# A change to a kernel

A Trainium2 kernel in Tile. Each change is traced through the code before it is run; then its result is given, and at the end why.

## The inputs

From the reference program:

~~~python
kernel_name = 'mk_seq_preln_d2_jaxref_r8_10c911'
~~~

The reference program's inputs, by name, type and shape:

~~~text
L0_attn_x: float32 [16, 512, 128]
L0_attn_Wq: float32 [128, 128]
L0_attn_Wk: float32 [128, 128]
L0_attn_Wv: float32 [128, 128]
L0_ffn_w_gate: int32 [384, 128]
L0_ffn_w_up: int32 [384, 128]
L0_ffn_w_down: int32 [128, 384]
L1_attn_mask: int32 [2, 256]
L1_attn_Wq: float32 [128, 128]
L1_attn_Wk: float32 [128, 128]
L1_attn_Wv: float32 [128, 128]
L1_attn_gq: float32 [8]
L1_attn_bq: float32 [8]
L1_attn_gk: float32 [8]
L1_attn_bk: float32 [8]
L1_attn_Wo: float32 [128, 128]
L1_attn_bo: float32 [128]
L1_ffn_norm_w: float32 [128]
L1_ffn_router_w: float32 [128, 8]
L1_ffn_w1: float32 [8, 128, 256]
L1_ffn_w3: float32 [8, 128, 256]
L1_ffn_w2: float32 [8, 256, 128]
~~~

## The kernel

This version passes the check below. Parts that the changes do not touch are left out, as marked.

~~~python
import math
from contextlib import ExitStack
from functools import partial
import concourse.bass as bass
import concourse.tile as tile
from concourse import mybir
from concourse.masks import make_identity
from concourse._compat import with_exitstack
F32 = mybir.dt.float32
I32 = mybir.dt.int32
BF16 = mybir.dt.bfloat16
F32R = mybir.dt.float32r
AF = mybir.ActivationFunctionType
ALU = mybir.AluOpType
AX = mybir.AxisListType
P = 128
H = 16
HD = 8
G = 4
SL = H // G
PAIRS = ((0, 1), (2, 3))
W = 32
QD = 4 * (HD - 1)
VW = 168
STEPS = 2 * 4
LAG = STEPS + 1
PERIOD = SL * STEPS
BEHIND = PERIOD + 40
PARTS = (1, 2, 4, 5)
RANKS = ("second", "first", "second_max", "second_mask", "second_end", "first_end", "times_v")
HELD = 2
NEG = -(2.0 ** 100)
LOWEST = -3.0e38
LN_EPS = 1e-5
RMS_EPS = 1e-6
TOPK_EPS = 1e-9
LOOPS = 2
TOP_K = 2
REST = 4
GROUPS = (2, 4, 4, 2, 2)
ALL = 2
class InOrder:
    def __init__(self, tc, engine):
        self.tc, self.engine, self.last = tc, engine, None
    def __getattr__(self, name):
        method = getattr(self.engine, name)
        def call(*args, **kwargs):
            ins = method(*args, **kwargs)
            if self.last is not None:
                self.tc.add_manual_dep(
                    ins.ins, self.last.ins.name,
                    mybir.DependencyInfo(mybir.DependencyClass.NoSync, mybir.DependencyReason.DATA), reason="order",
                )
            self.last = ins
            return ins
        return call
@with_exitstack
def kernel_body(
    ctx: ExitStack,
    tc: tile.TileContext,
    x: bass.AP,
    a0_wq: bass.AP,
    a0_wk: bass.AP,
    a0_wv: bass.AP,
    f0_gate: bass.AP,
    f0_up: bass.AP,
    f0_down: bass.AP,
    a1_wq: bass.AP,
    a1_wk: bass.AP,
    a1_wv: bass.AP,
    a1_gq: bass.AP,
    a1_bq: bass.AP,
    a1_gk: bass.AP,
    a1_bk: bass.AP,
    a1_wo: bass.AP,
    a1_bo: bass.AP,
    f1_norm: bass.AP,
    f1_router: bass.AP,
# ... lines 79 to 82 left out
):
    nc = tc.nc
    B, S, D = x.shape
    NT = S // P
    HID = f0_gate.shape[0]
    NHC = HID // P
    E, _, F = f1_w1.shape
    NFC = F // P
    assert D == P and S == 512 and NT == 4 and NFC == 2
    const = ctx.enter_context(tc.tile_pool(name="const", bufs=1))
    wpool = ctx.enter_context(tc.tile_pool(name="wpool", bufs=1))
    pads = ctx.enter_context(tc.tile_pool(name="pads", bufs=1))
    xs = ctx.enter_context(tc.tile_pool(name="xs", bufs=2))
    work = ctx.enter_context(tc.tile_pool(name="work", bufs=2))
    small = ctx.enter_context(tc.tile_pool(name="small", bufs=2))
    dram = ctx.enter_context(tc.tile_pool(name="dram", bufs=1, space=bass.MemoryType.DRAM))
    ps_w = ctx.enter_context(tc.tile_pool(name="ps_w", bufs=6, space=bass.MemoryType.PSUM))
    ps_a = ctx.enter_context(tc.tile_pool(name="ps_a", bufs=2, space=bass.MemoryType.PSUM))
    def bank(name):
        return ps_w.tile([P, 512], F32, tag="bank", name=name)
    def acc_tile(name):
        return ps_a.tile([P, 512], F32, tag="acc", name=name)
    ident = const.tile([P, P], F32, name="ident")
    make_identity(nc, ident)
    mhalf = const.tile([P, NT], F32, name="mhalf")
    nc.gpsimd.memset(mhalf, -0.5)
    ones_r = const.tile([P, P], F32R, name="ones_r")
    nc.gpsimd.memset(ones_r.bitcast(F32), 1.0)
    ident_r = const.tile([P, P], F32R, name="ident_r")
    nc.vector.tensor_copy(ident_r, ident)
    ident_b = const.tile([P, P], BF16, name="ident_b")
    nc.vector.tensor_copy(ident_b, ident)
    later_f = work.tile([P, P], F32, tag="xn", name="later_f")
    nc.gpsimd.memset(later_f, 0.0)
    nc.gpsimd.affine_select(
        out=later_f, in_=later_f, pattern=[[-1, P]],
        compare_op=ALU.is_ge, fill=NEG, base=0, channel_multiplier=1,
    )
    mask = const.tile([P, S], BF16, name="mask")
# ... lines 122 to 124 left out
    tri = const.tile([P, P], F32, name="tri")
    nc.gpsimd.memset(tri, 1.0)
    nc.gpsimd.affine_select(
        out=tri, in_=tri, pattern=[[1, P]], compare_op=ALU.is_gt, fill=0.0, base=0, channel_multiplier=-1,
    )
    MAXB = max(GROUPS) * NT
    MAXT = TOP_K * MAXB + E - 1
    goes_on = const.tile([P, E, MAXB], F32, name="goes_on")
    nc.gpsimd.memset(goes_on, 1.0)
    nc.gpsimd.memset(goes_on[:, :, 0:1], 0.0)
    count_i = const.tile([1, MAXT], I32, name="count_i")
    nc.gpsimd.iota(count_i, pattern=[[1, MAXT]], base=0, channel_multiplier=0)
    count = const.tile([1, MAXT], F32, name="count")
    nc.vector.tensor_copy(count, count_i)
    halves_f = work.tile([P, P], F32, tag="xn", name="halves_f")
# ... lines 140 to 142 left out
    halves = const.tile([P, P], F32R, name="halves")
    nc.vector.tensor_copy(halves, halves_f)
    order = const.tile([P, E], F32, name="order")
# ... lines 146 to 148 left out
    x_first = xs.tile([P, NT, D], F32, tag="x0", name="x0_0")
    nc.sync.dma_start(x_first, x[0].rearrange("(t p) d -> p t d", p=P))
    def row(src, n, name):
        t = const.tile([P, n], F32, name=name)
        nc.scalar.dma_start(t, src.unsqueeze(0).to_broadcast([P, n]))
        return t
    def transposed(dst, blocks):
        for i in range(0, len(blocks), 4):
            part = blocks[i : i + 4]
            pt = bank("pt_w")
            for j, blk in enumerate(part):
                pe.transpose(pt[:, j * P : (j + 1) * P], blk, ident)
            dve.tensor_copy(dst[:, i * P : (i + len(part)) * P], pt[:, : len(part) * P])
            yield 0
    def attn_weights(t, ws, name):
        raw = work.tile([P, 4, D], F32, tag="e_c", name=f"raw_{name}", bufs=3)
        for i, w in enumerate(ws):
            nc.sync.dma_start(raw[:, i, :], w)
        yield from transposed(t, [raw[:, i, :] for i in range(len(ws))])
    def int_weights(t, w, nblk, name):
        raw = work.tile([P, nblk, P], I32, tag="e_c", name=f"rawi_{name}", bufs=3)
        nc.sync.dma_start(raw, w)
        yield 0
        fl = work.tile([P, nblk, P], F32, tag="e_c", name=f"rawf_{name}", bufs=3)
        dve.tensor_copy(fl, raw)
        dve.tensor_scalar(fl, fl, 1.0 / 127.0, None, ALU.mult)
        yield 0
        yield from transposed(t, [fl[:, i, :] for i in range(nblk)])
    w0T = wpool.tile([P, 3 * D], F32, name="wT_a0")
    for _ in attn_weights(w0T, [a0_wq, a0_wk, a0_wv], "a0"):
        pass
    wgT = wpool.tile([P, NHC * P], F32, name="wT_gate")
    wuT = wpool.tile([P, NHC * P], F32, name="wT_up")
    wdT = wpool.tile([P, NHC * P], F32, name="wT_down")
    w1T = wpool.tile([P, 4 * D], F32, name="wT_a1")
    def later_weights():
        yield from int_weights(wgT, f0_gate.rearrange("(c p) d -> p c d", p=P), NHC, "gate")
        yield from int_weights(wuT, f0_up.rearrange("(c p) d -> p c d", p=P), NHC, "up")
        yield from int_weights(wdT, f0_down.rearrange("d (c h) -> d c h", h=P), NHC, "down")
        yield from attn_weights(w1T, [a1_wq, a1_wk, a1_wv, a1_wo], "a1")
        w1_heads = w1T[:, : 2 * D].rearrange("p (h d) -> p h d", d=HD)
        w1_mean = small.tile([P, 2 * H], F32, tag="wmean", name="w1_mean", bufs=1)
        dve.tensor_reduce(w1_mean, w1_heads, AX.X, ALU.add)
        dve.scalar_tensor_tensor(
            w1_heads, w1_mean.unsqueeze(2).to_broadcast([P, 2 * H, HD]), -1.0 / HD, w1_heads, ALU.mult, ALU.add
        )
        yield 0
        for i, (g, b) in enumerate(((a1_gq, a1_bq), (a1_gk, a1_bk))):
            for dst, src in ((gains, g), (shifts, b)):
                r = row(src, HD, f"row_{i}_{dst is gains}")
                yield 0
                dve.tensor_copy(dst[:, i], r.unsqueeze(1).to_broadcast([P, H, HD]))
    bo_r = row(a1_bo, D, "bo_r")
    norm_r = row(f1_norm, D, "norm_r")
    gains = const.tile([P, 2, H, HD], F32, name="gains")
    shifts = const.tile([P, 2, H, HD], F32, name="shifts")
    router_sb = wpool.tile([P, E], F32, name="router_sb")
    nc.scalar.dma_start(router_sb, f1_router)
    WC = 2 * F + NFC * D
    wcat = dram.tile([E, P, WC], F32, name="wcat")
    sent = [dram.tile([MAXT * P, D], F32, name=f"sent{i}") for i in range(2)]
    back = [dram.tile([MAXT * P, D], F32, name=f"back{i}") for i in range(2)]
    def prepare_experts():
        nc.sync.dma_start(wcat[:, :, 0:F], f1_w1)
        nc.sync.dma_start(wcat[:, :, F : 2 * F], f1_w3)
        for c in range(NFC):
            nc.sync.dma_start(
                wcat[:, :, 2 * F + c * D : 2 * F + (c + 1) * D], f1_w2[:, c * P : (c + 1) * P, :]
            )
        zero = work.tile([P, 4, D], F32, tag="gath", name="zero", bufs=1)
        nc.vector.memset(zero, 0.0)
        for t in sent:
            for i in range(0, MAXT, 4):
                n = min(4, MAXT - i)
                nc.sync.dma_start(t[i * P : (i + n) * P, :].rearrange("(i p) d -> p i d", p=P), zero[:, :n, :])
    nkeep = [dram.tile([P, NT, D], F32, name=f"nkeep{b}") for b in range(B)]
    zkeep = [dram.tile([P, NT, D], F32, name=f"zkeep{b}") for b in range(B)]
    xkeep = [dram.tile([P, NT, D], F32, name=f"xkeep{b}") for b in range(B)]
    mps = [pads.tile([P, NT * G, W], F32, name=f"mpad{k}") for k in range(2)]
    for t in mps:
        nc.gpsimd.memset(t, 0.0)
    qk_pads = [pads.tile([P, 2, NT, H, W], F32, name=f"qk{i}") for i in range(2)]
    nc.gpsimd.memset(qk_pads[1][:, 0, :, :, QD:], 0.0)
    nc.gpsimd.memset(qk_pads[1][:, 1, :, :, QD:], 1.0)
    v_pads = [[pads.tile([P, NT, VW], F32, name=f"vpad{i}_{j}") for j in range(2)] for i in range(2)]
# ... lines 234 to 238 left out
    def rest(n=REST):
        for _ in range(n):
            yield 0
    def rsqrt(dst, src, eps):
        pool.tensor_scalar(dst, src, eps, None, ALU.add)
        pool.tensor_tensor(dst, dst, mhalf, ALU.pow)
    def layernorm(src, name, xn=None, tag="xn", bufs=2):
        st = small.tile([P, NT, 6], F32, tag="st", name=f"st_{name}")
        mv = small.tile([P, NT, 2], F32, tag="mv", name=f"mv_{name}")
# ... lines 248 to 254 left out
        rs = small.tile([P, NT], F32, tag="rs", name=f"rs_{name}")
        rsqrt(rs, mv[:, :, 1], LN_EPS)
        yield from rest(2)
        off = small.tile([P, NT], F32, tag="off", name=f"off_{name}")
        dve.scalar_tensor_tensor(off, mv[:, :, 0], -1.0, rs, ALU.mult, ALU.mult)
        yield 0
        if xn is None:
            xn = work.tile([P, NT, D], F32, tag=tag, name=f"{tag}_{name}", bufs=bufs)
# ... lines 263 to 269 left out
    def feature_major(src, name, tag, then=0, bufs=1):
        pt = bank(f"pt_{name}")
        for t in range(NT):
            pe.transpose(pt[:, t * P : (t + 1) * P], src[:, t, :], ident)
        xT = work.tile([P, S], F32, tag=tag, name=f"{tag}_{name}", bufs=bufs)
        act.copy(xT, pt)
        yield then
        return xT
    def project(xT, wT, i, name):
        out = bank(f"p{'qkv'[i]}_{name}")
        for t in range(NT):
            pe.matmul(
                out[:, t * P : (t + 1) * P], xT[:, t * P : (t + 1) * P], wT[:, i * D : (i + 1) * D],
                start=True, stop=True,
            )
        return out
    def put_v(v, vp):
        act.copy(
            vp[:, :, : H * (HD + 1)].rearrange("p t (h w) -> p t h w", w=HD + 1)[:, :, :, :HD],
            v.rearrange("p (t h d) -> p t h d", t=NT, d=HD),
        )
    def put_half(src, qk, i, low):
        n = src.shape[-1]
        cols = qk[:, i, :, :, : 4 * n].rearrange("p t h (a d c) -> p (t h) a d c", a=2, c=2)
        if i == 0:
            v = src.unsqueeze(3).to_broadcast([P, NT * H, n, 2])
            hi, lo = cols[:, :, 0], cols[:, :, 1]
        else:
            v = src.unsqueeze(2).to_broadcast([P, NT * H, 2, n])
            hi, lo = cols[:, :, :, :, 0], cols[:, :, :, :, 1]
        if low:
            dve.tensor_tensor(lo.bitcast(F32R), v, hi, ALU.subtract)
        else:
            act.copy(hi.bitcast(F32R), v)
    def flip(dst, src, stop=True):
        pe.matmul(dst, src.rearrange("p g w -> p (g w)").bitcast(F32R), ident_r, start=True, stop=stop)
    def by_head(bank_):
        return bank_.rearrange("p (r d) -> p r d", d=HD)
    def rsqrt_newton(y, x, n, name):
        t = small.tile([P, n], F32, tag="nwt", name=f"nwt_{name}", bufs=1)
        dve.tensor_scalar(t.bitcast(I32), x.bitcast(I32), 1, None, ALU.logical_shift_right)
        dve.tensor_scalar(y.bitcast(I32), t.bitcast(I32), -1.0, float(0x5F3759DF), ALU.mult, ALU.add)
        for _ in range(3):
            dve.scalar_tensor_tensor(t, x, -0.5, y, ALU.mult, ALU.mult)
            dve.tensor_tensor(t, t, y, ALU.mult)
            dve.scalar_tensor_tensor(y, t, 1.5, y, ALU.add, ALU.mult)
            yield 0
    plan, begins = {}, {}
    groups, x2s = {}, {}
    turned = {"a": 0, "c": 0}
    def at(slot, part, do, rank):
        plan.setdefault((slot, part), []).append((rank, do))
    def begin(slot, part, steps, end=None, n=None):
        begins.setdefault((slot, part), []).append((steps, end, n))
    def after(later, earlier):
        tc.add_manual_dep(
            later.ins, earlier.ins.name,
            mybir.DependencyInfo(mybir.DependencyClass.Sync, mybir.DependencyReason.DATA), reason="rows",
        )
    def attention(base, qk, vp, mp, o, causal, scale, stream, name):
        qkT, qmT, mx, acc, es, s1, s2 = {}, {}, {}, {}, {}, {}, {}
        part = 3 if causal else 0
        def turn(s):
            qkT[s] = work.tile([P, 2, S], F32R, tag=f"qkT_{stream}", name=f"qkT_{name}_{s}", bufs=3)
            for i in range(2):
                yield 0
                pt = bank(f"pqk_{name}_{s}_{i}")
                for t in range(NT):
                    flip(pt[:, t * P : (t + 1) * P], qk[:, i, t, s * G : (s + 1) * G])
                act.copy(qkT[s][:, i], pt)
            turned[stream] += 1
        def second(s, i):
            c, hs = i // 2, PAIRS[i % 2]
            q0 = c * P if causal else 0
            sc = s2[s, i] = [bank(f"s2_{name}_{s}_{i}_{j}")[:, : S - q0] for j in range(2)]
            for j, g in enumerate(hs):
                pe.matmul(
                    sc[j], qkT[s][g * W : (g + 1) * W, 1, c * P : (c + 1) * P],
                    qkT[s][g * W : (g + 1) * W, 0, q0:], start=True, stop=False,
                )
        def first(s, i):
            if i == 0:
                mx[s] = small.tile([P, NT, G], F32, tag=f"mx_{stream}", name=f"mx_{name}_{s}")
            t, hs = i // 2, PAIRS[i % 2]
            n = (t + 1) * P if causal else S
            sc = s1[s, i] = [bank(f"s1_{name}_{s}_{i}_{j}")[:, :n] for j in range(2)]
            for j, g in enumerate(hs):
                pe.matmul(
                    sc[j], qkT[s][g * W : (g + 1) * W, 0, t * P : (t + 1) * P],
                    qkT[s][g * W : (g + 1) * W, 1, :n], start=True, stop=True,
                )
        def second_max(s, i):
            for sc, g in zip(s2[s, i], PAIRS[i % 2]):
                pe.matmul(
                    sc, halves[g * W : (g + 1) * W, :], qmT[s][g * W : (g + 1) * W, :], start=False, stop=True
                )
        def second_mask(s, i):
            for sc in s2[s, i]:
                pe.matmul(sc[:, :P], later, ident_b, start=False, stop=True)
        def second_end(s, i):
            c, hs = i // 2, PAIRS[i % 2]
            sc = s2.pop((s, i))
            e = work.tile([P, 2, S], F32, tag=f"e_{stream}", name=f"e_{name}_{s}_{i}", bufs=3)
            for j, g in enumerate(hs):
                es[s, c, g] = e[:, j, : sc[j].shape[-1]]
                act.activation(es[s, c, g], sc[j], AF.Exp, scale=scale)
        def first_end(s, i):
            for g, sc in zip(PAIRS[i % 2], s1.pop((s, i))):
                top = mx[s][:, i // 2, g : g + 1]
                if causal:
                    n = sc.shape[-1]
                    masked = work.tile([P, S], F32, tag="masked", name=f"masked_{name}_{s}_{i}_{g}", bufs=1)
                    dve.tensor_tensor_reduce(
                        masked[:, :n], sc, mask[:, S - n :], 1.0, LOWEST, ALU.add, ALU.max, top
                    )
                else:
                    dve.tensor_reduce(top, sc, AX.X, ALU.max)
        def maxima(s):
            yield 0
            mxf = mx.pop(s).rearrange("p t g -> p (t g)")
            w = QD + 2 if causal else 0
            dve.tensor_scalar(mp[:, :, w].bitcast(F32R), mxf, -1.0, None, ALU.mult)
            dve.scalar_tensor_tensor(
                mp[:, :, w + 1].bitcast(F32R), mxf, -1.0, mp[:, :, w], ALU.mult, ALU.subtract
            )
            yield from rest(3)
            pm = bank(f"pm_{name}_{s}")
            for t in range(NT):
                block = slice(t * P, (t + 1) * P)
                flip(pm[:, block], mp[:, t * G : (t + 1) * G, :], stop=not causal)
                if causal:
                    pe.matmul(pm[:, block], ident_r, qkT[s][:, 0, block], start=False, stop=True)
            if causal:
                act.copy(qkT[s][:, 0], pm)
                return
            qmT[s] = work.tile([P, S], F32R, tag=f"qmT_{stream}", name=f"qmT_{name}_{s}")
            act.copy(qmT[s], pm)
        def times_v(s, c):
            if c == 0:
                acc[s] = acc_tile(f"acc_{name}_{s}")
            q0 = c * P if causal else 0
            for g in range(G):
                v0 = (s * G + g) * (HD + 1)
                pe.matmul(
                    acc[s][g * W : (g + 1) * W, q0:], vp[:, c, v0 : v0 + W], es.pop((s, c, g)),
                    start=(c == 0), stop=(c == NT - 1),
                )
        def finish(s):
            yield 0
            oT = work.tile([P, S], F32, tag=f"oT_{stream}", name=f"oT_{name}_{s}", bufs=1)
            act.copy(oT, acc.pop(s))
            yield from rest(4)
            po = bank(f"po_{name}_{s}")
            for t in range(NT):
                pe.transpose(po[:, t * P : (t + 1) * P], oT[:, t * P : (t + 1) * P], ident)
            heads = po.rearrange("p (t g w) -> p (t g) w", g=G, w=W)
            rden = small.tile([P, NT * G], F32, tag=f"rden_{stream}", name=f"rden_{name}_{s}")
            dve.reciprocal(rden, heads[:, :, HD])
            dve.tensor_tensor(
                o()[:, :, s * G * HD : (s + 1) * G * HD].rearrange("p t (g d) -> p t g d", d=HD),
                heads[:, :, :HD].rearrange("p (t g) d -> p t g d", g=G),
                rden.rearrange("p (t g) -> p t g", g=G).unsqueeze(3).to_broadcast([P, NT, G, HD]),
                ALU.mult,
            )
        for s in range(SL):
            b0 = base + STEPS * s
            begin(b0 - 2, 0, turn(s))
            for i in range(STEPS):
                passes = [(second, b0 + LAG + i), (first, b0 + i)]
                passes += [(second_mask if causal else second_max, b0 + LAG + i)]
                passes += [(second_end, b0 + LAG + i), (first_end, b0 + i)]
                for do, slot in passes:
                    at(slot, part, partial(do, s, i), RANKS.index(do.__name__))
                if i % 2:
                    slot = b0 + LAG + i + (1 if causal else 0)
                    at(slot, 5, partial(times_v, s, i // 2), RANKS.index("times_v"))
            begin(b0 + STEPS - 1, part + 1, maxima(s))
            begin(b0 + LAG + STEPS + (1 if causal else 0), 0, finish(s))
    def front(b):
        base = PERIOD * b
        qk, vp = qk_pads[0], v_pads[0][b % 2]
        t = {} if b else {"x": x_first}
        def load():
            yield 0
            if not t:
                t["x"] = xs.tile([P, NT, D], F32, tag="x0", name=f"x0_{b}")
                nc.sync.dma_start(t["x"], x[b].rearrange("(t p) d -> p t d", p=P))
        def heads():
            yield 0
            xn, _, _ = yield from layernorm(t["x"], f"a{b}")
            xT = yield from feature_major(xn, f"a{b}", then=1, tag="xT_a", bufs=1)
            assert turned["a"] == SL * b
            q = by_head(project(xT, w0T, 0, f"a{b}"))
            put_half(q, qk, 0, False)
            yield 0
            put_half(q, qk, 0, True)
            k = by_head(project(xT, w0T, 1, f"a{b}"))
            put_half(k, qk, 1, False)
            yield -1
            put_half(k, qk, 1, True)
            put_v(project(xT, w0T, 2, f"a{b}"), vp)
            t["ready"] = True
        def o():
            if "o" not in t:
                t["o"] = work.tile([P, NT, D], F32, tag="o_a", name=f"o_a{b}", bufs=1)
            return t["o"]
        def forward():
            yield 0
            x1 = xs.tile([P, NT, D], F32, tag="x1", name=f"x1_{b}", bufs=1)
            pool.tensor_tensor(x1, t["x"], o(), ALU.add)
            yield from rest(3)
            xn, _, _ = yield from layernorm(x1, f"f{b}")
            xT = yield from feature_major(xn, f"f{b}", then=1, tag="xT_fc", bufs=1)
            hT = work.tile([P, 4, S], F32, tag="big", name=f"hT_{b}", bufs=1)
            for c in range(NHC):
                g = bank(f"fg_{b}_{c}")
                pe.matmul(g, wgT[:, c * P : (c + 1) * P], xT, start=True, stop=True)
                th = work.tile([P, S], F32, tag="th", name=f"th_{b}_{c}")
                act.activation(th, g, AF.Tanh, scale=0.5)
                yield 0
                u = bank(f"fu_{b}_{c}")
                pe.matmul(u, wuT[:, c * P : (c + 1) * P], xT, start=True, stop=True)
                dve.scalar_tensor_tensor(th, th, 1.0, g, ALU.add, ALU.mult)
                yield -1
                dve.tensor_tensor(hT[:, c, :], th, u, ALU.mult)
                yield 1
            po = bank(f"fo_{b}")
            for k in range(NT):
                for c in range(NHC):
                    pe.matmul(
                        po[:, k * P : (k + 1) * P], hT[:, c, k * P : (k + 1) * P],
                        wdT[:, c * P : (c + 1) * P], start=(c == 0), stop=(c == NHC - 1),
                    )
                yield 0 if k + 1 < NT else -1
            x2 = xs.tile([P, NT, D], F32, tag="x2", name=f"x2_{b}")
            dve.scalar_tensor_tensor(
                x2.rearrange("p t d -> p (t d)"), po, 0.5, x1.rearrange("p t d -> p (t d)"),
                ALU.mult, ALU.add,
            )
            x2s[b] = x2
        begin(base - 18, 0, load())
        begin(base - 13, 0, heads(), base - 3, 15)
        attention(base, qk, vp, mps[0], o, False, 1.0 / math.sqrt(D), "a", f"a{b}")
        begin(base + PERIOD + LAG + 2, 0, forward(), base + PERIOD + LAG + 16, 25)
    def middle(b):
        base = PERIOD * b + BEHIND
        qk, vp = qk_pads[1], v_pads[1][b % 2]
        t = {}
        def heads():
            yield 0
            xn, _, _ = yield from layernorm(x2s[b], f"c{b}")
            xT = yield from feature_major(xn, f"c{b}", tag="xT_fc", bufs=1)
            n = NT * H
            both = work.tile([P, 2, 2, n, HD], F32, tag="big", name=f"both_c{b}", bufs=1)
            sq, rows = both[:, 0], both[:, 1]
            for i in range(2):
                pj = project(xT, w1T, i, f"c{b}")
                act.activation(sq[:, i], by_head(pj), AF.Square)
                act.copy(rows[:, i], by_head(pj))
                yield 0
            put_v(project(xT, w1T, 2, f"c{b}"), vp)
            var = small.tile([P, 2 * n], F32, tag="lnv", name=f"lnv_c{b}", bufs=1)
            dve.tensor_reduce(var, sq.rearrange("p i r d -> p (i r) d"), AX.X, ALU.add)
            dve.tensor_scalar(var, var, 1.0 / HD, LN_EPS, ALU.mult, ALU.add)
            yield 0
            rs = small.tile([P, 2 * n], F32, tag="lnr", name=f"lnr_c{b}", bufs=1)
            yield from rsqrt_newton(rs, var, 2 * n, f"c{b}")
            assert turned["c"] == SL * b
            for i in (1, 0):
                dve.tensor_tensor(
                    rows[:, i], rows[:, i], rs[:, i * n : (i + 1) * n].unsqueeze(2).to_broadcast([P, n, HD]), ALU.mult
                )
                if i:
                    put_half(rows[:, 1, :, : HD - 1], qk, 1, False)
                yield 0
            q, kept = (v.rearrange("p (t h) d -> p t (h d)", t=NT) for v in (rows[:, 0], sq[:, 0]))
            gq, gk, bq, bk = (
                v[:, i].rearrange("p h d -> p (h d)").unsqueeze(1).to_broadcast([P, NT, D]) for v in (gains, shifts) for i in range(2)
            )
            pool.tensor_tensor(q, q, gq, ALU.mult)
            yield 0
            pool.tensor_tensor(q, q, bq, ALU.add)
            yield 0
            put_half(rows[:, 1, :, : HD - 1], qk, 1, True)
            pool.tensor_tensor(kept, q, bk, ALU.mult)
            yield from rest(2)
            shift = var[:, :n]
            dve.tensor_reduce(shift, sq[:, 0], AX.X, ALU.add)
            yield 0
            dve.tensor_tensor(q, q, gk, ALU.mult)
            q = sq[:, 1, :, : HD - 1]
            dve.tensor_tensor(
                q, rows[:, 0, :, : HD - 1], rows[:, 0, :, HD - 1 :].to_broadcast([P, n, HD - 1]), ALU.subtract
            )
            put_half(q, qk, 0, False)
            yield 0
            ends = qk[:, 0].rearrange("p t h w -> p (t h) w")
            dve.tensor_copy(ends[:, :, QD].bitcast(F32R), shift)
            dve.tensor_tensor(ends[:, :, QD + 1].bitcast(F32R), shift, ends[:, :, QD], ALU.subtract)
            yield 0
            put_half(q, qk, 0, True)
            t["ready"] = True
        def o():
            if "o" not in t:
                t["o"] = work.tile([P, NT, D], F32, tag="o_c", name=f"o_c{b}", bufs=1)
            return t["o"]
        def close():
            yield 0
            x2 = x2s.pop(b)
            pool.tensor_tensor(x2, x2, bo_r.unsqueeze(1).to_broadcast([P, NT, D]), ALU.add)
            yield 0
            oT = yield from feature_major(o(), f"o{b}", tag="xT_om", bufs=1)
            po = bank(f"ao_{b}")
            for k in range(NT):
                pe.matmul(
                    po[:, k * P : (k + 1) * P], oT[:, k * P : (k + 1) * P], w1T[:, 3 * D : 4 * D],
                    start=True, stop=True,
                )
            x3 = xs.tile([P, NT, D], F32, tag="x3", name=f"x3_{b}", bufs=1)
            dve.tensor_tensor(
                x3.rearrange("p t d -> p (t d)"), po, x2.rearrange("p t d -> p (t d)"), ALU.add
            )
            nc.sync.dma_start(xkeep[b], x3)
            yield 0
            if b >= B - ALL:
                z, mv, rs = yield from layernorm(x3, f"m{b}", tag="qmT_a")
                ss = small.tile([P, NT], F32, tag="ss", name=f"ss_m{b}")
                pool.tensor_tensor(ss, rs, rs, ALU.mult)
                pool.tensor_tensor(ss, ss, mv[:, :, 1], ALU.mult)
                yield 0
                yield from all_experts(b, z, ss)
                return
            i = next(i for i in range(len(GROUPS)) if b < sum(GROUPS[: i + 1]))
            if i not in groups:
                groups[i] = Group(i)
            z, mv, rs = yield from layernorm(x3, f"m{b}", x3)
            nc.sync.dma_start(zkeep[b], z)
            ss = small.tile([P, NT], F32, tag="ss", name=f"ss_m{b}")
            pool.tensor_tensor(ss, rs, rs, ALU.mult)
            pool.tensor_tensor(ss, ss, mv[:, :, 1], ALU.mult)
            zn = yield from normed(z, ss, f"m{b}_0", z)
            nc.sync.dma_start(nkeep[b], zn)
            yield from route(zn, groups[i], b - groups[i].first, f"m{b}_0", tag="xT_om", bufs=1)
            if b == sum(GROUPS[: i + 1]) - 1:
                running.append(i)
        begin(base - 13, 0, heads(), base - 3, 24)
        attention(base, qk, vp, mps[1], o, True, 1.0, "c", f"c{b}")
        start = base + PERIOD + LAG + 2
        if b < B - ALL:
            begin(start, 0, close(), start + 20, 26)
        else:
            begin(start, 0, close())
    class Group:
        def __init__(self, i):
            self.i = i
            self.first = sum(GROUPS[:i])
            self.n = GROUPS[i]
            self.blocks = self.n * NT
            self.tiles = TOP_K * self.blocks + E - 1
            self.loop(0)
        def loop(self, k):
            name = f"{self.i}_{k}"
            nb = self.blocks
            self.chosen = small.tile([P, TOP_K, E, MAXB], F32, tag="chosen", name=f"chosen_{name}")[:, :, :, :nb]
            self.cw = small.tile([P, TOP_K, MAXB], F32, tag="cw", name=f"cw_{name}", bufs=3)[:, :, :nb]
    class Unsorted:
        def __init__(self, name):
            self.chosen = small.tile([P, TOP_K, E, NT], F32, tag="chosen_u", name=f"chosen_{name}", bufs=1)
            self.cw = small.tile([P, TOP_K, NT], F32, tag="cw_u", name=f"cw_{name}", bufs=1)
        def weights(self):
            for i in range(TOP_K):
                dve.tensor_tensor(
                    self.chosen[:, i], self.chosen[:, i], self.cw[:, i].unsqueeze(1).to_broadcast([P, E, NT]), ALU.mult
                )
            dve.tensor_tensor(self.chosen[:, 0], self.chosen[:, 0], self.chosen[:, 1], ALU.add)
            return self.chosen[:, 0]
    def all_experts(b, z, ss):
        def fetch(e):
            w = work.tile([P, 2, S], F32R, tag="qkT_a", name=f"w_{name}_{e}", bufs=3)
            ws[e] = w.rearrange("p i s -> p (i s)").bitcast(F32)[:, :WC]
            nc.sync.dma_start(ws[e], wcat[e])
        def down(e):
            py = bank(f"py_{name}_{e}")
            for t in range(NT):
                for c in range(NFC):
                    pe.matmul(
                        py[:, t * P : (t + 1) * P], hs[e][:, c, t * P : (t + 1) * P],
                        ws[e][:, 2 * F + c * D : 2 * F + (c + 1) * D], start=(c == 0), stop=(c == NFC - 1),
                    )
            return py
        def add(e, py):
            for t in range(NT):
                dve.scalar_tensor_tensor(
                    z[:, t, :], py[:, t * P : (t + 1) * P], cw[:, e, t : t + 1], z[:, t, :], ALU.mult, ALU.add
                )
        for loop in range(LOOPS):
            name = f"u{b}_{loop}"
            ws, hs = {}, {}
            for e in range(2):
                fetch(e)
            if loop:
                ss = small.tile([P, NT], F32, tag="ss", name=f"ss_{name}")
                sq = work.tile([P, D], F32, tag="th", name=f"zsq_{name}")
                for t in range(NT):
                    act.activation(sq, z[:, t, :], AF.Square, accum_out=ss[:, t : t + 1])
                yield 0
                pool.tensor_scalar(ss, ss, 1.0 / D, None, ALU.mult)
            zn = yield from normed(z, ss, name)
            choice = Unsorted(name)
            zT = yield from route(zn, choice, 0, name, tag="oT_a", bufs=1)
            cw = choice.weights()
            yield 1
            u = py = None
            for e in range(E):
                hs[e] = work.tile([P, NFC, S], F32, tag="e_a", name=f"h_{name}_{e}", bufs=3)
                for c in range(NFC):
                    if u is not None:
                        dve.tensor_tensor(h, h, u, ALU.mult)
                    if py is not None:
                        add(e - 1, py)
                        py = None
                    h = hs[e][:, c]
                    g = bank(f"gg_{name}_{e}_{c}")
                    pe.matmul(g, ws[e][:, c * P : (c + 1) * P], zT, start=True, stop=True)
                    act.activation(h, g, AF.Tanh, scale=0.5)
                    yield 0
                    dve.scalar_tensor_tensor(h, h, 1.0, g, ALU.add, ALU.mult)
                    u = bank(f"gu_{name}_{e}_{c}")
                    pe.matmul(u, ws[e][:, F + c * P : F + (c + 1) * P], zT, start=True, stop=True)
                    if c == 0 and e:
                        yield 1
                        py = down(e - 1)
                        if e + 1 < E:
                            fetch(e + 1)
                        yield -1
                    else:
                        yield 0 if e + 1 < E or c == 0 else -1
            dve.tensor_tensor(h, h, u, ALU.mult)
            yield 0
# ... lines 709 to 713 left out
        xold = work.tile([P, NT, D], F32, tag="o_a", name=f"xold_u{b}", bufs=1)
# ... lines 715 to 719 left out
    def normed(z, ss, name, zn=None):
        rsqrt(ss, ss, RMS_EPS)
        yield from rest(2)
        if zn is None:
            zn = work.tile([P, NT, D], F32, tag="zn", name=f"zn_{name}", bufs=1)
        for t in range(NT):
            dve.scalar_tensor_tensor(
                zn[:, t, :], z[:, t, :], ss[:, t : t + 1], norm_r, ALU.mult, ALU.mult
            )
            if t % 2:
                yield 0
        return zn
    def route(zn, grp, k, name, **place):
        zT = yield from feature_major(zn, name, **place)
        n = NT * E
        pl = bank(f"pl_{name}")
        for t in range(NT):
            pe.matmul(
                pl[:, t * E : (t + 1) * E], zT[:, t * P : (t + 1) * P], router_sb, start=True, stop=True
            )
        logits = pl[:, :n].rearrange("p (t e) -> p t e", e=E)
        stat = small.tile([P, 2, NT], F32, tag="stat", name=f"stat_{name}")
        dve.tensor_reduce(stat[:, 0], logits, AX.X, ALU.max)
        sc = small.tile([P, NT, E], F32, tag="score", name=f"score_{name}")
        dve.tensor_tensor(sc, logits, stat[:, 0].unsqueeze(2).to_broadcast([P, NT, E]), ALU.subtract)
        yield 0
        act.activation(sc, sc, AF.Exp)
        yield 0
        tot = small.tile([P, NT], F32, tag="tot", name=f"tot_{name}")
        dve.tensor_reduce(tot, sc, AX.X, ALU.add)
        dve.reciprocal(tot, tot)
        dve.tensor_tensor(sc, sc, tot.unsqueeze(2).to_broadcast([P, NT, E]), ALU.mult)
        yield 0
        place = small.tile([P, NT], F32, tag="place", name=f"place_{name}")
        for i in range(TOP_K):
            key = small.tile([P, NT, E], F32, tag="key", name=f"key_{name}_{i}")
            dst = grp.chosen[:, i, :, k * NT : (k + 1) * NT].rearrange("p e t -> p t e")
            dve.tensor_reduce(stat[:, i], sc, AX.X, ALU.max)
            dve.tensor_tensor(key, sc, stat[:, i].unsqueeze(2).to_broadcast([P, NT, E]), ALU.is_equal)
            dve.tensor_tensor(key, key, order.unsqueeze(1).to_broadcast([P, NT, E]), ALU.mult)
            dve.tensor_reduce(place, key, AX.X, ALU.max)
            dve.tensor_tensor(dst, key, place.unsqueeze(2).to_broadcast([P, NT, E]), ALU.is_equal)
            if i == 0:
                dve.scalar_tensor_tensor(sc, dst, -2.0, sc, ALU.mult, ALU.add)
            yield 0
        dve.scalar_tensor_tensor(tot, stat[:, 0], TOPK_EPS, stat[:, 1], ALU.add, ALU.add)
        dve.reciprocal(tot, tot)
        dve.scalar_tensor_tensor(
            grp.cw[:, :, k * NT : (k + 1) * NT], stat, 0.5,
            tot.unsqueeze(1).to_broadcast([P, TOP_K, NT]), ALU.mult, ALU.mult,
        )
        yield 0
        return zT
    running = []
    fetched = {loop: [] for loop in range(LOOPS)}
    def dispatch(grp, loop, dst, name):
        nb, n = grp.blocks, E * grp.blocks
        flat = small.tile([P, E * MAXB], F32, tag="flat", name=f"flat_{name}", bufs=1)[:, :n]
# ... lines 778 to 780 left out
        go = small.tile([P, E * MAXB], F32, tag="go", name=f"go_{name}", bufs=1)[:, :n]
# ... lines 782 to 785 left out
        upto = small.tile([P, E * MAXB], F32, tag="upto", name=f"upto_{name}", bufs=1)[:, :n]
# ... lines 787 to 789 left out
        ti = small.tile([P, E], I32, tag="ti", name=f"ti_{name}", bufs=1)
        tl = small.tile([P, 3, E], F32, tag="tl", name=f"tl_{name}", bufs=1)
# ... lines 792 to 806 left out
        picked = small.tile([P, TOP_K, E, MAXB], F32, tag="picked", name=f"picked_{name}", bufs=1)[:, :, :, :nb]
        for i in range(TOP_K):
            dve.tensor_tensor(picked[:, i], grp.chosen[:, i], upto3, ALU.mult)
        placef = small.tile([P, TOP_K, MAXB], F32, tag="placef", name=f"placef_{name}", bufs=1)[:, :, :nb]
        dve.tensor_reduce(placef, picked.rearrange("p k e j -> p k j e"), AX.X, ALU.add)
        places = small.tile([P, TOP_K, MAXB], I32, tag="places", name=f"places_{name}")
# ... lines 813 to 815 left out
        ends = small.tile([1, MAXT, E], F32, tag="ends", name=f"ends_{name}", bufs=1)[:, :nt]
# ... lines 817 to 820 left out
        ef = small.tile([1, MAXT], F32, tag="ef", name=f"ef_{name}", bufs=1)[:, :nt]
        dve.tensor_reduce(ef, ends, AX.X, ALU.add)
        owner = small.tile([1, MAXT], I32, tag="owner", name=f"owner_{name}")
# ... lines 824 to 826 left out
        grp.sends = []
        for k in range(grp.n):
            zn = work.tile([P, NT, D], F32, tag="znl", name=f"znl_{name}_{k}", bufs=1)
            nc.sync.dma_start(zn, nkeep[grp.first + k])
            yield from rest()
            for t in range(NT):
                for i in range(TOP_K):
                    j = k * NT + t
                    ins = pool.indirect_dma_start(
                        out=dst, out_offset=bass.IndirectOffsetOnAxis(ap=places[:, i, j : j + 1], axis=0),
                        in_=zn[:, t, :], in_offset=None,
                    )
                    tc.declare_no_dep(ins.ins, group=key, reason="rows apart")
                    tc.add_to_no_dep_group(key, ins.ins)
                    for load in fetched[loop]:
                        after(ins, load)
                    grp.sends.append(ins)
                    yield 0
        fetched[loop] = []
        grp.places, grp.owner = places, owner
    def tiles(grp, src, dst, loads, name):
        batches = [(q, min(4, grp.tiles - q)) for q in range(0, grp.tiles, 4)]
        def fetch_rows(q, n):
            rows = work.tile([P, 4, D], F32, tag="rows", name=f"rows_{name}_{q}")
            load = nc.sync.dma_start(
                rows[:, :n, :], src[q * P : (q + n) * P, :].rearrange("(i p) d -> p i d", p=P)
            )
            for ins in grp.sends:
                after(load, ins)
            loads.append(load)
            return rows
        def fetch(i):
            w = work.tile([P, WC], F32, tag="w", name=f"w_{name}_{i}", bufs=4)
            e = nc.sync.value_load(grp.owner[0:1, i : i + 1], min_val=0, max_val=E - 1)
            nc.sync.dma_start(w, wcat[bass.ds(e, 1), :, :].rearrange("e p c -> p (e c)"))
            ws[i] = w
# ... lines 863 to 867 left out
        for b, (q, n) in enumerate(batches):
# ... lines 869 to 871 left out
            rT = work.tile([P, S], F32, tag="rT", name=f"rT_{name}_{q}", bufs=1)
# ... lines 873 to 877 left out
            y = work.tile([P, 4, D], F32, tag="y", name=f"y_{name}_{q}", bufs=1)
            hs = []
            for i in range(n + 1):
                if i:
                    g, u = gu[:, :F], gu[:, F : 2 * F]
                    dve.scalar_tensor_tensor(h, h, 1.0, g, ALU.add, ALU.mult)
                    dve.tensor_tensor(h, h, u, ALU.mult)
                    hs.append(h)
                if i < n:
                    gu = bank(f"gu_{name}_{q}_{i}")
# ... lines 888 to 892 left out
                    h = work.tile([P, F], F32, tag="h", name=f"h_{name}_{q}_{i}", bufs=4)
                    act.activation(h, gu[:, :F], AF.Tanh, scale=0.5)
                    yield 0 if i + 1 < n else -1
            for i0 in range(0, n, 2):
                yield 0
# ... lines 898 to 912 left out
    def experts(grp):
        for loop in range(LOOPS):
            name = f"{grp.i}_{loop}"
            yield from dispatch(grp, loop, sent[loop], name)
            yield from rest()
            yield from tiles(grp, sent[loop], back[loop], fetched[loop], name)
            yield from rest()
            places, cw = grp.places, grp.cw
            if loop + 1 < LOOPS:
                grp.loop(loop + 1)
            for k in range(grp.n):
                b = grp.first + k
                z = work.tile([P, NT, D], F32, tag="z", name=f"z_{name}_{k}")
                nc.sync.dma_start(z, zkeep[b])
                got = work.tile([P, NT, TOP_K, D], F32, tag="gath", name=f"got_{name}_{k}", bufs=1)
                for t in range(NT):
                    for i in range(TOP_K):
                        j = k * NT + t
                        pool.indirect_dma_start(
                            out=got[:, t, i, :], out_offset=None, in_=back[loop][: grp.tiles * P, :],
                            in_offset=bass.IndirectOffsetOnAxis(ap=places[:, i, j : j + 1], axis=0),
                        )
                        yield 0
                yield from rest()
                for t in range(NT):
                    for i in range(TOP_K):
                        j = k * NT + t
                        dve.scalar_tensor_tensor(
                            z[:, t, :], got[:, t, i, :], cw[:, i, j : j + 1], z[:, t, :],
                            ALU.mult, ALU.add,
                        )
                    yield 0
                if loop + 1 < LOOPS:
                    nc.sync.dma_start(zkeep[b], z)
                    ss = small.tile([P, NT], F32, tag="ss", name=f"ss_{name}_{k}")
                    sq = work.tile([P, D], F32, tag="y", name=f"zsq_{name}_{k}", bufs=1)
                    for t in range(NT):
                        act.activation(sq, z[:, t, :], AF.Square, accum_out=ss[:, t : t + 1])
                    yield 0
                    pool.tensor_scalar(ss, ss, 1.0 / D, None, ALU.mult)
                    zn = yield from normed(z, ss, f"{name}_{k}")
                    nc.sync.dma_start(nkeep[b], zn)
                    yield from route(zn, grp, k, f"r{name}_{k}", tag="xT_r", bufs=1)
                else:
                    xold = work.tile([P, NT, D], F32, tag="znl", name=f"xold_{name}_{k}", bufs=1)
                    nc.sync.dma_start(xold, xkeep[b])
                    yield from rest()
                    pool.tensor_tensor(z, xold, z, ALU.add)
                    nc.sync.dma_start(out[b].rearrange("(t p) d -> p t d", p=P), z)
    def expert_steps(grp):
        dispatched = 6 + grp.n * (REST + TOP_K * NT)
        batches = (grp.tiles + 3) // 4
        mixed = grp.n * ((TOP_K + 1) * NT + REST)
        return LOOPS * (dispatched + 3 * REST + 9 * batches + mixed) + grp.n * (15 + REST)
    def prepare():
        yield 0
        prepare_experts()
    class Task:
        def __init__(self, steps, begin=None, end=None, n=None):
            self.steps, self.begin, self.end, self.n = steps, begin, end, n
            self.done = self.holds = 0
            self.change = next(steps)
        def step(self):
            nonlocal held
            if held + self.change > HELD:
                return None
            held += self.change
            self.holds += self.change
            self.done += 1
            self.change = next(self.steps, None)
            return self.change is not None
        def part(self, now):
            if self.end is not None and not self.holds:
                if self.done >= self.n * (now - self.begin) / (self.end - self.begin):
                    return None
            return self.step()
    begin(-5, 0, later_weights())
    begin(STEPS, 0, prepare())
    for b in range(B):
        middle(b)
        front(b)
    tasks, active, due, rate, held = [], None, 0.0, 0.0, 0
    last = max(slot for slot, _ in [*plan, *begins])
    slot = min(slot for slot, _ in begins) - 1
    while slot < last or tasks or active is not None or running:
        slot += 1
        for part in range(6):
            now = slot + part / 6
            tasks += [Task(steps, now, end, n) for steps, end, n in begins.get((slot, part), [])]
            for rank, do in sorted(plan.get((slot, part), ()), key=lambda entry: entry[0]):
                if rank < RANKS.index("times_v"):
                    do()
            if part in PARTS:
                tasks = [task for task in tasks if task.part(now) is not False]
                due = min(due + rate, 2.0)
                while due >= 1.0 and active is not None:
                    done = active.step()
                    if done is None:
                        break
                    due -= 1.0
                    if done is False:
                        active = None
                if active is None and running:
                    i = running.pop(0)
                    grp = groups.pop(i)
                    active, due = Task(experts(grp)), 0.0
                    rate = expert_steps(grp) / (len(PARTS) * PERIOD * (GROUPS + (1.3,))[i + 1])
            for rank, do in plan.get((slot, part), ()):
                if rank == RANKS.index("times_v"):
                    do()
    assert not groups
_INS = [
    "L0_attn_x", "L0_attn_Wq", "L0_attn_Wk", "L0_attn_Wv",
    "L0_ffn_w_gate", "L0_ffn_w_up", "L0_ffn_w_down",
    "L1_attn_Wq", "L1_attn_Wk", "L1_attn_Wv", "L1_attn_gq", "L1_attn_bq", "L1_attn_gk", "L1_attn_bk",
    "L1_attn_Wo", "L1_attn_bo",
    "L1_ffn_norm_w", "L1_ffn_router_w", "L1_ffn_w1", "L1_ffn_w3", "L1_ffn_w2",
]
def kernel(**inputs):
    import numpy as _np
    import concourse.bacc as _bacc
    import concourse.tile as _tile
    from concourse import mybir as _mybir
    from concourse.bass_utils import run_bass_kernel_spmd as _run
    nc = _bacc.Bacc("TRN2", target_bir_lowering=False, num_devices=1)
    arrays, args = {}, []
    for name in _INS:
        a = _np.ascontiguousarray(inputs[name])
        arrays[f"in_{name}_dram"] = a
        args.append(nc.dram_tensor(f"in_{name}_dram", a.shape, _mybir.dt.from_np(a.dtype), kind="ExternalInput").ap())
    shape = tuple(inputs["L0_attn_x"].shape)
    args.append(nc.dram_tensor("out_0_dram", shape, _mybir.dt.float32, kind="ExternalOutput").ap())
    with _tile.TileContext(nc) as tc:
        kernel_body(tc, *args)
    r = _run(nc, [arrays], core_ids=[0])
    return r.results[0]["out_0_dram"]
~~~

## The check

Each version is built for the chip and then run in the instruction-level simulator with its race detector on. The run must end, and the outputs must be finite and agree with the reference within bounds. A version can fail by a data race, a semaphore race, a deadlock, NaN or inf, wrong values, a read of memory that it has not written, or a refusal by the build. The simulator fills memory that was never written with NaN and refuses most reads of bytes that still belong to an earlier tile. Tile gives a tile its slot at its first write; tiles of one tag take their slots in the order in which the code first writes them, while other ready work may be reordered; a deadlock over slots is found when the kernel is built.

## Change 1, to the kernel above

~~~diff
--- before.py
+++ after.py
@@ -25,8 +25,9 @@
 STEPS = 2 * 4
 LAG = STEPS + 1
 PERIOD = SL * STEPS
-BEHIND = PERIOD + 40
-PARTS = (1, 2, 4, 5)
+BEHIND = PERIOD + 41
+NPARTS = 7
+PARTS = (1, 4, 5, 6)
 RANKS = ("second", "first", "second_max", "second_mask", "second_end", "first_end", "times_v")
 HELD = 2
 NEG = -(2.0 ** 100)
@@ -39,6 +40,8 @@
 REST = 4
 GROUPS = (2, 4, 4, 2, 2)
 ALL = 2
+LOG=[]
+SLOT=[None]
 class InOrder:
     def __init__(self, tc, engine):
         self.tc, self.engine, self.last = tc, engine, None
@@ -46,6 +49,7 @@
         method = getattr(self.engine, name)
         def call(*args, **kwargs):
             ins = method(*args, **kwargs)
+            LOG.append((SLOT[0], type(self.engine).__name__, self.engine, name, args, kwargs))
             if self.last is not None:
                 self.tc.add_manual_dep(
                     ins.ins, self.last.ins.name,
@@ -319,8 +323,8 @@
     turned = {"a": 0, "c": 0}
     def at(slot, part, do, rank):
         plan.setdefault((slot, part), []).append((rank, do))
-    def begin(slot, part, steps, end=None, n=None):
-        begins.setdefault((slot, part), []).append((steps, end, n))
+    def begin(slot, part, steps, end=None, n=None, ahead=0):
+        begins.setdefault((slot, part), []).append((steps, end, n, ahead))
     def after(later, earlier):
         tc.add_manual_dep(
             later.ins, earlier.ins.name,
@@ -441,10 +445,9 @@
                 for do, slot in passes:
                     at(slot, part, partial(do, s, i), RANKS.index(do.__name__))
                 if i % 2:
-                    slot = b0 + LAG + i + (1 if causal else 0)
-                    at(slot, 5, partial(times_v, s, i // 2), RANKS.index("times_v"))
+                    at(b0 + LAG + i + 1, 2, partial(times_v, s, i // 2), RANKS.index("times_v"))
             begin(b0 + STEPS - 1, part + 1, maxima(s))
-            begin(b0 + LAG + STEPS + (1 if causal else 0), 0, finish(s))
+            begin(b0 + LAG + STEPS, 2, finish(s))
     def front(b):
         base = PERIOD * b
         qk, vp = qk_pads[0], v_pads[0][b % 2]
@@ -507,10 +510,10 @@
                 ALU.mult, ALU.add,
             )
             x2s[b] = x2
-        begin(base - 18, 0, load())
-        begin(base - 13, 0, heads(), base - 3, 15)
+        begin(base - 20, 0, load())
+        begin(base - 16, 0, heads(), base - 3, 12)
         attention(base, qk, vp, mps[0], o, False, 1.0 / math.sqrt(D), "a", f"a{b}")
-        begin(base + PERIOD + LAG + 2, 0, forward(), base + PERIOD + LAG + 16, 25)
+        begin(base + PERIOD + LAG + 2, 3, forward(), base + PERIOD + LAG + 14, 26)
     def middle(b):
         base = PERIOD * b + BEHIND
         qk, vp = qk_pads[1], v_pads[1][b % 2]
@@ -612,13 +615,13 @@
             yield from route(zn, groups[i], b - groups[i].first, f"m{b}_0", tag="xT_om", bufs=1)
             if b == sum(GROUPS[: i + 1]) - 1:
                 running.append(i)
-        begin(base - 13, 0, heads(), base - 3, 24)
+        begin(base - 17, 3, heads(), base - 3, 25)
         attention(base, qk, vp, mps[1], o, True, 1.0, "c", f"c{b}")
         start = base + PERIOD + LAG + 2
         if b < B - ALL:
-            begin(start, 0, close(), start + 20, 26)
+            begin(start, 3, close(), start + 28, 18, 5)
         else:
-            begin(start, 0, close())
+            begin(start, 3, close())
     class Group:
         def __init__(self, i):
             self.i = i
@@ -968,8 +971,8 @@
         yield 0
         prepare_experts()
     class Task:
-        def __init__(self, steps, begin=None, end=None, n=None):
-            self.steps, self.begin, self.end, self.n = steps, begin, end, n
+        def __init__(self, steps, begin, end, n, ahead):
+            self.steps, self.begin, self.end, self.n, self.ahead = steps, begin, end, n, ahead
             self.done = self.holds = 0
             self.change = next(steps)
         def step(self):
@@ -983,7 +986,7 @@
             return self.change is not None
         def part(self, now):
             if self.end is not None and not self.holds:
-                if self.done >= self.n * (now - self.begin) / (self.end - self.begin):
+                if self.done >= self.ahead + self.n * (now - self.begin) / (self.end - self.begin):
                     return None
             return self.step()
     begin(-5, 0, later_weights())
@@ -996,9 +999,9 @@
     slot = min(slot for slot, _ in begins) - 1
     while slot < last or tasks or active is not None or running:
         slot += 1
-        for part in range(6):
-            now = slot + part / 6
-            tasks += [Task(steps, now, end, n) for steps, end, n in begins.get((slot, part), [])]
+        for part in range(NPARTS):
+            now = slot + part / NPARTS
+            tasks += [Task(steps, now, *pace) for steps, *pace in begins.get((slot, part), [])]
             for rank, do in sorted(plan.get((slot, part), ()), key=lambda entry: entry[0]):
                 if rank < RANKS.index("times_v"):
                     do()
@@ -1015,7 +1018,7 @@
                 if active is None and running:
                     i = running.pop(0)
                     grp = groups.pop(i)
-                    active, due = Task(experts(grp)), 0.0
+                    active, due = Task(experts(grp), now, None, None, 0), 0.0
                     rate = expert_steps(grp) / (len(PARTS) * PERIOD * (GROUPS + (1.3,))[i + 1])
             for rank, do in plan.get((slot, part), ()):
                 if rank == RANKS.index("times_v"):
~~~

### Trace

1. Hunks in order.
   - `BEHIND` 72 to 73. A slot now has `NPARTS = 7` parts, and tasks step in parts 1, 4, 5, 6.
   - `LOG`, `SLOT`: Python lists, one append per wrapped call.
   - `begin` gains `ahead`, and the tuple grows to four.
   - `times_v` moves to part 2 of slot b0+LAG+i+1 for both streams. `finish` begins at b0+LAG+8 part 2. These touch tags `e_*` (3), `acc` (2), `oT_*` (1).
   - `load`, both `heads`, `forward` and `close` get new starts and paces. These touch `x0`, `x1`, `x2`, `x3`, `xT_fc`, `big`, `o_*`, `st/mv/rs/off`, `xn`.
   - `Task` takes four pace values, `part` adds `ahead`, and the loop runs over `NPARTS`.

2. Python names. `for steps, *pace in begins.get(...)` gives `pace = [end, n, ahead]`, and `Task(steps, now, *pace)` matches `(steps, begin, end, n, ahead)`. The experts call passes `now, None, None, 0`. `last = max(slot for slot, _ in [*plan, *begins])` reads keys only. `LOG.append` emits no instruction, and `SLOT[0]` is None. Nothing is undefined.

3. Does `times_v` find its `es`? For stream a, `second_end(s,i)` is at b0+9+i part 0, and `times_v(s,c)` at b0+9+2c+2 part 2. By then i=2c, 2c+1 and 2c+2 have run. That is three `e_a` tiles. The fourth comes one slot later, after `es.pop` has read the first two. For stream c, `second_end` is in part 3, so `times_v` in part 2 comes before the third tile. Last trip: c=3 at b0+17 part 2. Three slots suffice.

4. Does `finish` meet `acc[s]`? It is appended at b0+17 part 2, and construction stops at `yield 0`. Part 2 is not in `PARTS`, so `times_v(s,3)` runs first and `act.copy(oT, acc.pop(s))` comes in part 4. The next `acc` of that stream is written at b0+8+11=b0+19. Each stream owns at most one `acc` bank, two in all.

5. Is the maximum ready? For a, `maxima` is appended at b0+7 part 1, after `first_end` of part 0. It steps in parts 1, 4, 5, 6, so `qmT` is written by the end of slot b0+7, and `second_max` is at b0+9. For c, it starts in part 4 and ends at b0+8 part 1, while `second` is at b0+9 part 3. `qkT` tiles begin at b0-2, b0+6, b0+14, b0+22, and the first is last read at b0+16: three live, `bufs=3`.

6. Banks. Part 0 or 3 opens `second` 2 plus `first` 2, with `HELD` 2: six of six. The score passes of the two streams never share a part. Transient banks are opened in task parts, after the ends.

7. Layernorm is partly left out (its yields), so its count is needed. Visible yields are 3; call the hidden ones L. `close` yields 4 + (3+L) + normed 4 + route 7 = 18+L; the new pace is 5+18=23. Front `heads` yields 7+L with n=12; middle `heads` 20+L with n=25. All three agree on L=5, though that is an inference from constants.

8. The asserts on `turned`. The last turn of batch b-1 begins at base-10 part 0 and finishes in part 4 (base-9.43). Front `heads` reaches its assert on step 5+L=10: elapsed above 9·13/12=9.75, at base-6.25 or later. Middle `heads`: step 11+L=16, rate 25/13.57=1.842, elapsed 8.14, base-8.43. Both are after the turn. They end near base-5 and base-3.4, before the new turn at base-2.

9. Is `x2s[b]` present when middle `heads(b)` starts? `forward` begins at 32b+43.43, rate 26/11.57=2.247. Its last paced step is 22, at elapsed 9.35, so 52.86. Four more steps bring the write of `x2` to 53.86. `heads` makes its first step at 32b+56.57. Could `HELD` stall `forward`? Front `heads` holds near mod 26, while `forward` is at mod 11 to 23. The visible `-1` of tiles suggests one hold for experts, leaving one for `forward`. Parts of tiles are left out.

10. Single-slot tiles. Last `finish` of a batch: steps at base+41 parts 4, 5, 6, base+42 parts 1, 4, so `o` is complete at base+42.57. `forward` and `close` first act at base+43.57. `x0`: `forward` reads it at 43.57, and the load of b+2 into that slot is issued at 44.14. `x2`: two slots; x2_b is last read in `close` step 3 at 32b+114.86, thanks to `ahead`, and x2_{b+2} is written near 32b+118. `x3`: `close` ends by start+28, next write after start+32. `xT_fc` and `big`: forward 43 to 55, middle heads 56 to 70, next forward 75.

11. Now three layernorms come near each other on `mv/rs/off`, `bufs=2`. That is where a slot cycle could hide, since the engines are held in code order. Modulo 32, taking three hidden yields before rsqrt and two after: front `mv` dies at 21.6 and `rs` at about 23.7. `close` holds `mv` and `rs` from about 20 to 27.7, as `ss` reads them afterwards. Middle writes `mv` at about 25.6, `rs` at 26.1, `off` at 27.1. At each write only one earlier tile is live. `forward` finished its own by 16.3. `xn` likewise has at most two. No cycle, with about two slots to spare on `rs`.

12. The last two batches use `all_experts` (partly left out). With E of 8, close(14) needs about 125 steps, or 31 slots. close(15) starts 32 slots later, and takes its first hold 25 steps in. Group 4's experts now start near slot 559, so their holds delay close(14) by some steps. If both closes held one bank and wanted a second, the loop would never end. The gap of roughly 28 steps covers the expected handful of waits. Front tiles `qkT_a`, `oT_a`, `e_a` are idle after slot 523.

13. `chosen` (2 slots): group i+1 starts about when close of its last batch ends. The next group's first write is some 27 slots later, after the dispatch of loop 0. Data orders in DRAM and on rows are unchanged.

14. Weighing: no new operand or memory, only a new code order, which Tile synchronises. The riskiest new access is middle `heads` writing its `rs` tile while front's and close's are near. It closes because front's last `rs` use precedes it at the pace of `begin(base - 16, 0, heads(), base - 3, 12)`. A slot deadlock or a build assert is the residual risk. The forecast is a pass.

Verdict before the run: it passes the check (chance of passing: 83 in 100).

### Result

The version deadlocked.

~~~text
DeadlockException: Deadlock detected!
Tile w_u14_1_3_37771 (needed by I-37772, InstDMACopy from kernel.py::653) is waiting for a slot of tag 'qkT_a' of pool 'work' (bufs=3); all of that tag's slots are held by w_u14_1_0_37426, w_u14_1_1_37428, w_u14_1_2_37706.
Tile zn_4_0_1_37456 (needed by I-37457, InstTensorScalarPtr from kernel.py::51) is waiting for a slot of tag 'zn' of pool 'work' (bufs=1); all of that tag's slots are held by zn_u14_1_37453.
Tile z_4_1_1_38807 (needed by I-38808, InstDMACopy from kernel.py::929) is waiting for a slot of tag 'z' of pool 'work' (bufs=2); all of that tag's slots are held by z_4_0_1_37289, z_4_1_0_38709.
If the tiles on a line above must be live at the same time, raise bufs= for their tag or give some of them another tag.
  line 1048, in kernel: with _tile.TileContext(nc) as tc:
~~~

## Trying a fix

Line two is the root: tag `zn`, `bufs=1`, serves `normed` in both `all_experts` and `experts`. `zn_u14_1` (I-37453) is only half written when `normed` yields after `t=1`; I-37456 then starts `zn_4_0_1`. `InOrder` keeps that write ahead of the remaining `zn_u14_1` writes on the Vector engine, yet it needs their slot. Lines one and three likely follow. `close(13)`, now `start + 28, 18, 5`, starts group 4's experts near slot 560; at about 6 steps per slot, loop 0's second `normed` falls near 583. `close(14)`, from 564, reaches loop 1's about 70 steps later, near 582 (likely, as yields are left out). The tasks need separate slots. `th` has two of the right size, and its last `forward` ends near 534. That keeps the pace and needs no space.

~~~diff
--- before.py
+++ after.py
@@ -678,5 +678,7 @@
                 yield 0
                 pool.tensor_scalar(ss, ss, 1.0 / D, None, ALU.mult)
-            zn = yield from normed(z, ss, name)
+            zn = yield from normed(
+                z, ss, name, work.tile([P, NT, D], F32, tag="th", name=f"zn_{name}")
+            )
             choice = Unsorted(name)
             zT = yield from route(zn, choice, 0, name, tag="oT_a", bufs=1)
~~~

`zn` then belongs to `experts` alone, whose calls come one after another. In `th`, each batch adds `zn`, `zsq`, `zn` over two slots, with the first `zn` read before the third tile is written. Space stays equal, since 512 floats already fill a `th` slot. The small tags of `route` have two slots for the two tasks. What remains is a hidden overlap of `close(14)` and `close(15)` on `oT_a` or `chosen_u`, with only a few slots to spare. Chance of passing: 80 in 100.

The patched version passed the check.

The run confirms that a separate slot cures the fault; the patched version was not run on a chip. The overlap and the pace stay. In the try, "(I-37453)" and "I-37456" are tile numbers: the message says "needed by I-37457". Its slot 583 rests on yields in lines left out. The lines that make `dve` are left out too, but the message places I-37457 at line 51, which is `ins = method(*args, **kwargs)` in `InOrder`.

## Why change 1 failed

The deciding rules are slot at first write, from the check's description, and the manual order in `InOrder`, from the code. A tile's slot is free only after its last use, so with one slot no first write of another tile of the tag may stand in the enforced order after this tile's own first write and before the writes that its last reader needs. Before the change, likely only the pacing kept the two `normed` calls apart.

On a chip. The build stops while the instructions are being ordered, so no program exists and nothing reaches a chip.

The trace in hindsight. Step 12 went wrong. It saw that `close(14)` overlaps group 4's experts, but tested only `HELD` banks and the idle tags `qkT_a`, `oT_a`, `e_a`. Step 10 claimed to cover single-slot tiles and omitted `zn`. Nothing asked which bufs=1 tags the two tasks share.

Step 14's "no new operand or memory, only a new code order, which Tile synchronises" drew a false conclusion: the enforced order makes some interleavings unsatisfiable.

Step 10's 32b+114.86 for the last read of `x2` is also wrong: `close(b)` begins at 32b+116 part 3, so its third step is at 32b+116.86. That is still before the write near 32b+118, so the slip did not change that step's conclusion. Step 11's 27.7 for `close` is wrong as well: from 20.43, with 5 steps ahead and 18 over 27.57 slots, the step that reads `mv` and `rs` for `ss` falls near 29.7 on that step's own yields. The writes by middle `heads` still meet only one earlier live tile.

The kernel before the change has the same shared `zn`, and its build succeeded; the phase of its two tasks was not worked out. The precise slot of the meeting depends on yields in lines left out, but the message shows the meeting itself: the two numbers between tile 37453 and tile 37456 fit the writes of `zn_u14_1` for `t` of 0 and 1.

To carry over. When a change re-times generator tasks whose instructions are chained in code order, list every tag that two concurrent tasks share, those with bufs=1 first, and check whether a yield lies between a tile's first write and its last write or read. If so, a first write that finds all slots of the tag held must not come, through the enforced order or through data, before a use that every one of the holding tiles still needs to be freed.
